# A change to a kernel

A Trainium2 kernel in raw Bass. Each change is traced through the code before it is run; then its result is given, and at the end why.

## The inputs

The reference program's inputs, by name, type and shape:

~~~text
r_dense_t: float32 [512, 256]
ids: int32 [512, 26]
tbl_0: float32 [1000, 64]
tbl_1: float32 [125000, 64]
tbl_2: float32 [1000, 64]
tbl_3: float32 [12500, 64]
tbl_4: float32 [12500, 64]
tbl_5: float32 [12500, 64]
tbl_6: float32 [1000, 64]
tbl_7: float32 [12500, 64]
tbl_8: float32 [1000, 64]
tbl_9: float32 [1250, 64]
tbl_10: float32 [125000, 64]
tbl_11: float32 [1250, 64]
tbl_12: float32 [1250, 64]
tbl_13: float32 [1000, 64]
tbl_14: float32 [1000, 64]
tbl_15: float32 [1250, 64]
tbl_16: float32 [1000, 64]
tbl_17: float32 [1250, 64]
tbl_18: float32 [125000, 64]
tbl_19: float32 [1000, 64]
tbl_20: float32 [1250, 64]
tbl_21: float32 [1000, 64]
tbl_22: float32 [12500, 64]
tbl_23: float32 [1000, 64]
tbl_24: float32 [1000, 64]
tbl_25: float32 [1000, 64]
W_top1: float32 [768, 512]
b_top1: float32 [512]
W_top2: float32 [512, 256]
b_top2: float32 [256]
W_top3: float32 [256, 1]
L0_rec_Wd: float32 [128, 256]
L0_rec_gd: float32 [128]
L0_rec_bd: float32 [128]
L0_rec_Ws: float32 [128, 64]
L0_rec_gs: float32 [128]
L0_rec_bs: float32 [128]
L0_rec_Wsi: float32 [32, 26]
L0_rec_gsi: float32 [32]
L0_rec_bsi: float32 [32]
L0_rec_Wl: float32 [512, 528]
L0_rec_gl: float32 [512]
L0_rec_bl: float32 [512]
~~~

## The kernel

This version passes the check below.

~~~python
from contextlib import ExitStack
import numpy as np
import concourse.bass as bass
from concourse import mybir
ALU = mybir.AluOpType
ACT = mybir.ActivationFunctionType
AX = mybir.AxisListType
F32 = mybir.dt.float32
I32 = mybir.dt.int32
P = 128
VOCAB = [1000, 125000, 1000, 12500, 12500, 12500, 1000, 12500, 1000, 1250, 125000, 1250, 1250, 1000,
         1000, 1250, 1000, 1250, 125000, 1000, 1250, 1000, 12500, 1000, 1000, 1000]
NF = len(VOCAB)
D = 64
EW = 128
PR = 32
B = 512
CHUNKS = B // P
HALF = P // 2
TILES = HALF * NF // P
QUARTERS = 4
QB = HALF // QUARTERS
SLOTS = CHUNKS * QUARTERS
SPAN = 6
MAXD = 512
USED = 384
DENSE = 256
H1 = 512
H2 = 256
KZ = PR * PR // P
KU = USED // P
KD = DENSE // P
EPS = 1e-5
def first_sample(t):
    return P * t // NF
def tiles_of(q):
    end = [-(-(q1 + 1) * QB * NF // P) for q1 in range(QUARTERS)]
    begin = end[q - 1] if q else 0
    return begin, end[q] - begin
def mix_parts(q):
    parts = []
    for t in range(TILES):
        lo = max(q * QB, first_sample(t))
        hi = min((q + 1) * QB, (P * (t + 1) - 1) // NF + 1)
        if lo < hi:
            parts.append((t, lo - first_sample(t), lo - q * QB, hi - lo))
    return parts
PACK = {}
for _name, _width in (("eye", P), ("ws", EW), ("wsi", PR), ("gsi", PR), ("bsi", PR), ("gs", 1), ("gd", 1), ("bd", 1),
                      ("gl", USED // P), ("bl", USED // P), ("b1", H1 // P), ("b2", H2 // P), ("w3", H2 // P)):
    _at = max([end for _, end in PACK.values()], default=0)
    PACK[_name] = (_at, _at + _width)
PACKED = max(end for _, end in PACK.values())
def tower(nc, table, ids, offs, small, mixw, dense_t, wd_t, wl, w1, w2, out):
    with ExitStack() as ctx:
        def sb(name, shape, dt=F32):
            return ctx.enter_context(nc.sbuf_tensor(name, shape, dt))
        def psum(name, shape):
            return ctx.enter_context(nc.psum_tensor(name, shape, F32))
        def sem(name):
            return ctx.enter_context(nc.semaphore(name))
        turn_ps = psum("turn_ps", [P, 512])
        quad_ps = psum("quad_ps", [P, 512])
        mix_ps = psum("mix_ps", [P, 512])
        dots_ps = psum("dots_ps", [P, 512])
        proj_ps = psum("proj_ps", [P, 2, 2, 512])
        o_ps = [turn_ps[:], quad_ps[:], mix_ps[:], proj_ps[:, 0, 0, :]]
        bl_ps = mix_ps
        dense_ps = [proj_ps[:, 1, 0, :], proj_ps[:, 1, 1, :], proj_ps[:, 0, 0, :], proj_ps[:, 0, 1, :]]
        ovar_ps = proj_ps[:, 1, 0, :]
        h1_ps = [dots_ps[:], proj_ps[:, 0, 1, :], proj_ps[:, 1, 1, :], ovar_ps]
        h2_ps = o_ps[0:2]
        y_ps = o_ps[2][0:1, :]
        ids_sb = sb("ids_sb", [P, CHUNKS * TILES * 2], I32)
        offs_sb = sb("offs_sb", [P, CHUNKS * TILES * 2], I32)
        rows_sb = sb("rows_sb", [P, CHUNKS * TILES * 2], I32)
        e_rows = sb("e_rows", [P, TILES, 2 * D])
        e_unit = sb("e_unit", [P, TILES, 2 * D])
        e_cols = sb("e_cols", [P, 2, 4 * P])
        e_prod = sb("e_prod", [P, 4 * 2, D])
        var_n = sb("var_n", [P, 8])
        std_n = sb("std_n", [P, 8])
        rstd_n = sb("rstd_n", [P, 8])
        f_sb = sb("f_sb", [D + 1, 2, 2, 512])
        y_sq = sb("y_sq", [P, 2 * QB, PR])
        var_p = sb("var_p", [P, 2 * QB])
        std_p = sb("std_p", [P, 2 * QB])
        rstd_p = sb("rstd_p", [P, 2 * QB])
        y_a = sb("y_a", [P, 2 * QB, PR])
        y_b = sb("y_b", [P, 2 * QB, PR])
        feats = sb("feats", [P, 2, 2 * QB, PR + 1])
        z_mine = sb("z_mine", [P, CHUNKS, PR, PR])
        z_pairs = sb("z_pairs", [P, CHUNKS, 4, KZ, PR])
        small_sb = sb("small_sb", [P, PACKED])
        eye_sb, ws_sb, wsi_sb, gsi_sb, bsi_sb, gs_sb, gd_sb, bd_sb, gl_sb, bl_sb, b1_sb, b2_sb, w3_sb = (
            small_sb[:, begin:end] for begin, end in PACK.values())
        ones = sb("ones", [P, P])
        eps = sb("eps", [P, 1])
        mixw_sb = sb("mixw_sb", [P, TILES * SPAN, PR])
        mixw_mean = sb("mixw_mean", [P, TILES * SPAN])
        wsi_mean = sb("wsi_mean", [NF, 1])
        wsi_c = sb("wsi_c", [NF, PR])
        ws_mean = sb("ws_mean", [D, 1])
        ws_c = sb("ws_c", [D, EW])
        ws_rows = sb("ws_rows", [EW, 2, D])
        ws_grows = sb("ws_grows", [EW, D])
        gram = sb("gram", [P, P])
        proj_w = sb("proj_w", [D + 1, EW])
        dense_sb = sb("dense_sb", [P, KD, B])
        wd_sb = sb("wd_sb", [P, KD, EW])
        wd_mean = sb("wd_mean", [P, KD])
        wd_c = sb("wd_c", [P, KD, EW])
        x_sq = sb("x_sq", [P, B])
        x_std = sb("x_std", [P, B])
        x_rstd = sb("x_rstd", [P, B])
        x_unit = sb("x_unit", [P, B])
        x_sb = sb("x_sb", [P, B])
        wl_sb = sb("wl_sb", [P, KZ, MAXD])
        wl_mean = sb("wl_mean", [P, KZ])
        w1_sb = sb("w1_sb", [P, KU + KD, H1])
        w1_g = sb("w1_g", [P, KU, H1])
        b1_all = sb("b1_all", [P, H1 // P])
        w2_sb = sb("w2_sb", [P, H1 // P, H2])
        o_sq = sb("o_sq", [P, MAXD // P, B])
        o_std = sb("o_std", [P, B])
        o_rstd = sb("o_rstd", [P, B])
        h1_sum = o_sq
        z_unit = sb("z_unit", [P, KU, B])
        h1_dense = sb("h1_dense", [P, H1 // P, B])
        h1_sb = sb("h1_sb", [P, H1 // P, B])
        h2_sb = sb("h2_sb", [P, H2 // P, B])
        y_out = sb("y_out", [1, B])
        ids_in, small_in, mixw_in, dense_in = sem("ids_in"), sem("small_in"), sem("mixw_in"), sem("dense_in")
        w1_in, wl_in, w2_in, out_done = sem("w1_in"), sem("wl_in"), sem("w2_in"), sem("out_done")
        gathered = [sem(f"gathered{q}") for q in range(QUARTERS)]
        rows_ready = sem("rows_ready")
        consts = sem("consts")
        prep_dve, prep_pe, prep_act = sem("prep_dve"), sem("prep_pe"), sem("prep_act")
        turned, cols_ready, quad_done, var_ready, std_ready, unit_ready = (
            sem(n) for n in ("turned", "cols_ready", "quad_done", "var_ready", "std_ready", "unit_ready"))
        mixed, f_ready, projected, sq_ready, ssq_ready, stdp_ready = (
            sem(n) for n in ("mixed", "f_ready", "projected", "sq_ready", "ssq_ready", "stdp_ready"))
        y_ready, x_placed, dotted, z_saved, z_moved = (
            sem(n) for n in ("y_ready", "x_placed", "dotted", "z_saved", "z_moved"))
        chain = sem("chain")
        prod_done, rstdn_done, rstdp_done, y_unit, y_gained = (
            sem(n) for n in ("prod_done", "rstdn_done", "rstdp_done", "y_unit", "y_gained"))
        o_done, osq_done, ovar_done, ostd_done, zu_done = (
            sem(n) for n in ("o_done", "osq_done", "ovar_done", "ostd_done", "zu_done"))
        bl_done, b1_ready, dense_done, dense_saved, wl_mean_ready, wl_ready, w1_ready, h1_summed = (
            sem(n) for n in ("bl_done", "b1_ready", "dense_done", "dense_saved", "wl_mean_ready", "wl_ready",
                             "w1_ready", "h1_summed"))
        h1_done, h1_ready, h2_done, h2_ready, top_done, y_done = (
            sem(n) for n in ("h1_done", "h1_ready", "h2_done", "h2_ready", "top_done", "y_done"))
        block = ctx.enter_context(nc.Block())
        def slots(eng, stages, extra=()):
            latest = max(late for late, _ in stages)
            extra = dict(extra)
            def slot(chunk, q, s=None):
                for late, stage in stages:
                    if s is None or 0 <= s - late < SLOTS:
                        stage(chunk + (q - late) // QUARTERS, (q - late) % QUARTERS)
                if s in extra:
                    extra[s]()
            peeled = -(-latest // QUARTERS) * QUARTERS
            for s in range(peeled):
                slot(s // QUARTERS, s % QUARTERS, s)
            with eng.Fori(peeled // QUARTERS, CHUNKS) as chunk:
                for q in range(QUARTERS):
                    slot(chunk, q)
            for s in range(SLOTS, SLOTS + latest):
                slot(s // QUARTERS, s % QUARTERS, s)
        def wait(eng, semaphore, count):
            if not isinstance(count, int) or count > 0:
                eng.wait_ge(semaphore, count)
        @block.sync
        def _(sp):
            sp.dma_start(ids_sb[:], ids).then_inc(ids_in, 16)
            sp.dma_start(offs_sb[:], offs).then_inc(ids_in, 16)
            sp.dma_start(small_sb[:], small).then_inc(small_in, 16)
            sp.dma_start(wd_sb[:], wd_t).then_inc(dense_in, 16)
            sp.dma_start(dense_sb[:], dense_t).then_inc(dense_in, 16)
            sp.dma_start(mixw_sb[:], mixw).then_inc(mixw_in, 16)
            sp.dma_start(w1_sb[:], w1).then_inc(w1_in, 16)
            sp.dma_start(wl_sb[:], wl).then_inc(wl_in, 16)
            sp.dma_start(w2_sb[:], w2).then_inc(w2_in, 16)
            with sp.Fori(0, CHUNKS) as chunk:
                sp.wait_ge(z_saved, chunk * QUARTERS + QUARTERS)
                for k in range(4):
                    for c in range(4):
                        sp.dma_start(
                            z_pairs[PR * c:PR * (c + 1), bass.ds(chunk, 1), k, :, :],
                            z_mine[PR * k:PR * (k + 1), bass.ds(chunk, 1), KZ * c:KZ * (c + 1), :],
                        ).then_inc(z_moved, 16)
            sp.wait_ge(y_done, 1)
            sp.dma_start(out, y_out[:]).then_inc(out_done, 16)
            sp.wait_ge(out_done, 16)
        @block.gpsimd
        def _(pool):
            pool.memset(ones[:], 1.0).then_inc(consts, 1)
            pool.memset(eps[:], EPS).then_inc(consts, 1)
            pool.memset(gram[:], 0.0).then_inc(consts, 1)
            pool.wait_ge(rows_ready, 1)
            for chunk in range(CHUNKS):
                for q in range(QUARTERS):
                    wait(pool, unit_ready, QUARTERS * (chunk - 1) + q + 1)
                    t0, nt = tiles_of(q)
                    for t in range(t0, t0 + nt):
                        for ab in range(2):
                            col = (chunk * TILES + t) * 2 + ab
                            pool.indirect_dma_start(
                                out=e_rows[:, t, D * ab:D * (ab + 1)], out_offset=None, in_=table,
                                in_offset=bass.IndirectOffsetOnAxis(ap=rows_sb[:, col:col + 1], axis=0),
                            ).then_inc(gathered[q], 16)
        @block.tensor
        def _(pe):
            pe.wait_ge(small_in, 16)
            pe.wait_ge(consts, 3)
            pe.wait_ge(prep_dve, 2)
            pe.matmul(quad_ps[:, 0:PR], ones[0:NF, :], wsi_c[:], start=True, stop=True).then_inc(prep_pe, 1)
            pe.transpose(turn_ps[:, 0:D], ws_c[:], eye_sb[0:D, 0:D]).then_inc(prep_pe, 1)
            pe.wait_ge(prep_act, 2)
            pe.matmul(mix_ps[:, 0:D], ws_rows[:].rearrange("p a d -> p (a d)"), ws_rows[:, 0, :], start=True,
                      stop=True).then_inc(prep_pe, 1)
            pe.wait_ge(prep_act, 3)
            pe.transpose(dots_ps[0:D, 0:EW], ws_grows[:], eye_sb).then_inc(prep_pe, 1)
            pe.wait_ge(dense_in, 32)
            pe.wait_ge(prep_dve, 3)
            for j in range(KD):
                mm = pe.matmul(proj_ps[:, 0, 0, :], wd_c[:, j, :], dense_sb[:, j, :], start=(j == 0), stop=(j == KD - 1))
            mm.then_inc(prep_pe, 1)
            pe.wait_ge(prep_act, 4)
            pe.matmul(proj_ps[:, 0, 1, :], ones[:], x_sq[:], start=True, stop=True).then_inc(prep_pe, 1)
            pe.wait_ge(prep_act, 7)
            pe.wait_ge(prep_dve, 8)
            def top_dense():
                pe.wait_ge(w1_in, 16)
                for j in range(H1 // P):
                    for c in range(KU):
                        mm = pe.matmul(bl_ps[:, j:j + 1], w1_sb[:, c, P * j:P * (j + 1)], bl_sb[:, c:c + 1],
                                       start=(c == 0), stop=(c == KU - 1))
                mm.then_inc(bl_done, 1)
                for j in range(H1 // P):
                    for c in range(KD):
                        mm = pe.matmul(dense_ps[j], w1_sb[:, KU + c, P * j:P * (j + 1)], dense_sb[:, c, :],
                                       start=(c == 0), stop=(c == KD - 1))
                    mm.then_inc(dense_done, 1)
            def banks_back():
                pe.wait_ge(b1_ready, 1)
                pe.wait_ge(dense_saved, H1 // P)
            def turn(chunk, q):
                t0, nt = tiles_of(q)
                s = chunk * QUARTERS + q
                pe.wait_ge(gathered[q], chunk * (32 * nt) + 32 * nt)
                wait(pe, cols_ready, s)
                for t in range(nt):
                    mm = pe.transpose(turn_ps[:, P * t:P * (t + 1)], e_rows[:, t0 + t, :], eye_sb)
                mm.then_inc(turned, 1)
            def mix(chunk, q):
                s = chunk * QUARTERS + q
                pe.wait_ge(unit_ready, s + 1)
                wait(pe, f_ready, 2 * s)
                for n, (t, lo, at, number) in enumerate(mix_parts(q)):
                    mm = pe.matmul(mix_ps[:, PR * at:PR * (at + number)], e_unit[:, t, :],
                                   mixw_sb[:, SPAN * t + lo:SPAN * t + lo + number, :].rearrange("k b p -> k (b p)"),
                                   start=(n == 0), stop=(n == len(mix_parts(q)) - 1), skip_group_check=True)
                mm.then_inc(mixed, 1)
            def quad(chunk, q):
                _, nt = tiles_of(q)
                s = chunk * QUARTERS + q
                pe.wait_ge(cols_ready, s + 1)
                wait(pe, var_ready, s)
                for t in range(nt):
                    mm = pe.matmul(quad_ps[:, P * t:P * (t + 1)], e_cols[:, q % 2, P * t:P * (t + 1)], gram[:],
                                   start=True, stop=True)
                mm.then_inc(quad_done, 1)
            def dots(chunk, q):
                s = chunk * QUARTERS + q
                pe.wait_ge(y_ready, s + 1)
                pe.wait_ge(x_placed, s + 1)
                wait(pe, z_saved, s)
                for g in range(2 * QB // 4):
                    for k in range(4):
                        f = feats[:, q % 2, 4 * g + k, :]
                        mm = pe.matmul(dots_ps[PR * k:PR * (k + 1), PR * g:PR * (g + 1)], f[:, 1:PR + 1], f[:, 0:PR],
                                       start=True, stop=True)
                mm.then_inc(dotted, 1)
            def project(chunk, q):
                s = chunk * QUARTERS + q
                wait(pe, y_ready, s - 1)
                for ab in range(2):
                    pe.wait_ge(f_ready, 2 * s + ab + 1)
                    pe.matmul(proj_ps[:, q % 2, ab, :], proj_w[:], f_sb[:, q % 2, ab, :], start=True,
                              stop=True).then_inc(projected, 1)
            def chunks_o(j, first, number):
                for c in range(KZ):
                    mm = pe.matmul(o_ps[j][:, P * first:P * (first + number)], wl_sb[:, c, P * j:P * (j + 1)],
                                   z_pairs[:, first:first + number, :, c, :].rearrange("p s k g -> p (s k) g"),
                                   start=(c == 0), stop=(c == KZ - 1))
                return mm
            def early_o(j):
                if j == 0:
                    pe.wait_ge(wl_ready, 1)
                    pe.wait_ge(z_moved, 16 * 16 * (CHUNKS - 1))
                    pe.wait_ge(cols_ready, SLOTS)
                if j == 1:
                    pe.wait_ge(var_ready, SLOTS)
                if j == 2:
                    pe.wait_ge(f_ready, 2 * SLOTS)
                chunks_o(j, 0, CHUNKS - 1)
            slots(pe, [(1, quad), (2, mix), (0, turn), (4, dots), (2, project)],
                  extra=[(0, top_dense), (1, banks_back)] + [(SLOTS + 1 + j, lambda j=j: early_o(j)) for j in range(3)])
            pe.wait_ge(y_unit, SLOTS)
            chunks_o(3, 0, CHUNKS - 1)
            pe.wait_ge(z_moved, 16 * 16 * CHUNKS)
            for j in range(MAXD // P):
                chunks_o(j, CHUNKS - 1, 1).then_inc(o_done, 1)
            for j in range(MAXD // P):
                pe.wait_ge(osq_done, j + 1)
                mm = pe.matmul(ovar_ps, ones[:], o_sq[:, j, :], start=(j == 0), stop=(j == MAXD // P - 1))
            mm.then_inc(ovar_done, 1)
            pe.wait_ge(z_saved, SLOTS)
            pe.wait_ge(w1_ready, 1)
            pe.wait_ge(w2_in, 16)
            for j in range(H1 // P):
                if j == H1 // P - 1:
                    pe.wait_ge(ostd_done, 1)
                for c in range(KU):
                    pe.wait_ge(zu_done, c + 1)
                    mm = pe.matmul(h1_ps[j], w1_g[:, c, P * j:P * (j + 1)], z_unit[:, c, :], start=(c == 0),
                                   stop=(c == KU - 1))
                mm.then_inc(h1_done, 1)
            for c in range(H1 // P):
                pe.wait_ge(h1_ready, c + 1)
                for j in range(H2 // P):
                    mm = pe.matmul(h2_ps[j], w2_sb[:, c, P * j:P * (j + 1)], h1_sb[:, c, :], start=(c == 0),
                                   stop=(c == H1 // P - 1), skip_group_check=True)
                    if c == H1 // P - 1:
                        mm.then_inc(h2_done, 1)
            for c in range(H2 // P):
                pe.wait_ge(h2_ready, c + 1)
                mm = pe.matmul(y_ps, w3_sb[:, c:c + 1], h2_sb[:, c, :], start=(c == 0), stop=(c == H2 // P - 1))
            mm.then_inc(top_done, 1)
        @block.scalar
        def _(act):
            act.wait_ge(small_in, 16)
            act.wait_ge(consts, 3)
            act.wait_ge(prep_pe, 1)
            for half in range(2):
                for ab in range(2):
                    last = act.copy(f_sb[D:D + 1, half, ab, :].rearrange("p (b q) -> p b q", q=PR),
                                    quad_ps[D:D + 1, 0:PR].unsqueeze(1).to_broadcast([1, QB, PR]))
            last.then_inc(prep_act, 1)
            act.wait_ge(prep_pe, 2)
            act.copy(ws_rows[:], turn_ps[:, 0:D].unsqueeze(1).to_broadcast([P, 2, D])).then_inc(prep_act, 1)
            act.activation(ws_grows[:], turn_ps[:, 0:D], ACT.Copy, scale=gs_sb[:, 0:1]).then_inc(prep_act, 1)
            act.wait_ge(prep_pe, 5)
            act.activation(x_sq[:], proj_ps[:, 0, 0, :], ACT.Square).then_inc(prep_act, 1)
            act.wait_ge(prep_pe, 6)
            act.activation(x_std[:], proj_ps[:, 0, 1, :], ACT.Sqrt, bias=eps[:, 0:1], scale=1.0 / EW).then_inc(prep_act, 1)
            act.wait_ge(prep_pe, 3)
            act.copy(gram[0:D, 0:D], mix_ps[0:D, 0:D])
            act.copy(gram[D:P, D:P], mix_ps[D:P, 0:D]).then_inc(prep_act, 1)
            act.wait_ge(prep_pe, 4)
            act.copy(proj_w[D:D + 1, :], ws_sb[D:D + 1, :])
            act.copy(proj_w[0:D, :], dots_ps[0:D, 0:EW]).then_inc(prep_act, 1)
            def square(chunk, q):
                s = chunk * QUARTERS + q
                act.wait_ge(projected, 2 * s + 2)
                wait(act, ssq_ready, s)
                act.activation(y_sq[:].rearrange("p b q -> p (b q)"),
                               proj_ps[:, q % 2, :, :].rearrange("p a n -> p (a n)"), ACT.Square).then_inc(sq_ready, 1)
            def save_cols(chunk, q):
                _, nt = tiles_of(q)
                s = chunk * QUARTERS + q
                act.wait_ge(turned, s + 1)
                wait(act, quad_done, s - 1)
                act.copy(e_cols[:, q % 2, 0:P * nt], turn_ps[:, 0:P * nt]).then_inc(cols_ready, 1)
            def save_f(chunk, q):
                s = chunk * QUARTERS + q
                act.wait_ge(mixed, s + 1)
                wait(act, projected, 2 * s - 2)
                for ab in range(2):
                    act.copy(f_sb[0:D, q % 2, ab, :], mix_ps[D * ab:D * (ab + 1), :]).then_inc(f_ready, 1)
            def root_n(chunk, q):
                s = chunk * QUARTERS + q
                act.wait_ge(var_ready, s + 1)
                act.activation(std_n[:], var_n[:], ACT.Sqrt, bias=eps[:, 0:1], scale=1.0 / EW).then_inc(std_ready, 1)
            def root_p(chunk, q):
                s = chunk * QUARTERS + q
                act.wait_ge(ssq_ready, s + 1)
                act.activation(std_p[:], var_p[:], ACT.Sqrt, bias=eps[:, 0:1], scale=1.0 / PR).then_inc(stdp_ready, 1)
            def place_x(chunk, q):
                s = chunk * QUARTERS + q
                act.wait_ge(prep_dve, 8)
                wait(act, dotted, s - 1)
                x = x_sb[:].rearrange("p (s k q a i) -> p s k q a i", s=CHUNKS, k=4, q=QUARTERS, a=2)
                for ab in range(2):
                    src = x[:, bass.ds(chunk, 1), :, q, ab, :].rearrange("p s k i -> p (s i) k")
                    last = act.copy(feats[:, q % 2, QB * ab:QB * (ab + 1), 0].rearrange("p (i k) -> p i k", k=4), src)
                last.then_inc(x_placed, 1)
            def save_z(chunk, q):
                s = chunk * QUARTERS + q
                act.wait_ge(dotted, s + 1)
                n = 2 * QB // 4
                act.copy(z_mine[:, bass.ds(chunk, 1), :, n * q:n * (q + 1)].rearrange("p s c g -> p (s c) g"),
                         dots_ps[:, 0:PR * n].rearrange("p (g c) -> p c g", c=PR)).then_inc(z_saved, 1)
            def save_dense():
                act.wait_ge(b1_ready, 1)
                for j in range(H1 // P):
                    act.wait_ge(dense_done, j + 1)
                    act.activation(h1_dense[:, j, :], dense_ps[j], ACT.Identity,
                                   bias=b1_all[:, j:j + 1]).then_inc(dense_saved, 1)
            def centre_wl():
                act.wait_ge(wl_mean_ready, 1)
                for c in range(KZ):
                    last = act.activation(wl_sb[:, c, :], wl_sb[:, c, :], ACT.Identity, bias=wl_mean[:, c:c + 1])
                last.then_inc(wl_ready, 1)
            def gain_w1():
                for c in range(KU):
                    last = act.activation(w1_g[:, c, :], w1_sb[:, c, :], ACT.Copy, scale=gl_sb[:, c:c + 1])
                last.then_inc(w1_ready, 1)
            slots(act, [(3, square), (3, root_p), (2, save_f), (1, root_n), (0, save_cols), (3, place_x), (4, save_z)],
                  extra=[(0, save_dense), (2, centre_wl), (3, gain_w1)])
            for j in range(MAXD // P):
                act.wait_ge(o_done, j + 1)
                act.activation(o_sq[:, j, :], o_ps[j], ACT.Square).then_inc(osq_done, 1)
            act.wait_ge(ovar_done, 1)
            act.activation(o_std[:], ovar_ps, ACT.Sqrt, bias=eps[:, 0:1], scale=1.0 / MAXD).then_inc(ostd_done, 1)
            for j in range(H1 // P):
                act.wait_ge(h1_summed, j + 1)
                act.activation(h1_sb[:, j, :], h1_sum[:, j, :], ACT.Relu).then_inc(h1_ready, 1)
            for j in range(H2 // P):
                act.wait_ge(h2_done, j + 1)
                act.activation(h2_sb[:, j, :], h2_ps[j], ACT.Relu, bias=b2_sb[:, j:j + 1]).then_inc(h2_ready, 1)
            act.wait_ge(top_done, 1)
            act.copy(y_out[:], y_ps).then_inc(y_done, 1)
        @block.vector
        def _(dve):
            links = [0]
            def link(instruction):
                links[0] += 1
                instruction.then_inc(chain, 1)
                dve.wait_ge(chain, links[0])
            def centre(out, in_, mean, width):
                link(dve.tensor_reduce(mean, in_, AX.X, ALU.add))
                link(dve.tensor_scalar(mean, mean, 1.0 / width, None, ALU.mult))
                return dve.tensor_tensor(out, in_, mean.unsqueeze(2).to_broadcast(list(in_.shape)), ALU.subtract)
            dve.wait_ge(ids_in, 32)
            dve.tensor_tensor(rows_sb[:], ids_sb[:], offs_sb[:], ALU.add).then_inc(rows_ready, 1)
            dve.wait_ge(small_in, 16)
            centre(ws_c[:].unsqueeze(1), ws_sb[0:D, :].unsqueeze(1), ws_mean[:], EW).then_inc(prep_dve, 1)
            centre(wsi_c[:].unsqueeze(1), wsi_sb[0:NF, :].unsqueeze(1), wsi_mean[:], PR).then_inc(prep_dve, 1)
            dve.wait_ge(dense_in, 32)
            centre(wd_c[:], wd_sb[:], wd_mean[:], EW).then_inc(prep_dve, 1)
            dve.wait_ge(mixw_in, 16)
            centre(mixw_sb[:], mixw_sb[:], mixw_mean[:], PR).then_inc(prep_dve, 1)
            dve.wait_ge(prep_act, 5)
            dve.reciprocal(x_rstd[:], x_std[:]).then_inc(prep_dve, 1)
            dve.wait_ge(prep_dve, 5)
            dve.tensor_tensor(x_unit[:], proj_ps[:, 0, 0, :], x_rstd[:], ALU.mult).then_inc(prep_dve, 1)
            dve.wait_ge(prep_dve, 6)
            dve.tensor_scalar(x_sb[:], x_unit[:], gd_sb[:, 0:1], bd_sb[:, 0:1], ALU.mult, ALU.add).then_inc(prep_dve, 1)
            dve.memset(var_n[:], 1.0).then_inc(prep_dve, 1)
            dve.wait_ge(prep_dve, 8)
            def variance_p(chunk, q):
                s = chunk * QUARTERS + q
                dve.wait_ge(sq_ready, s + 1)
                wait(dve, stdp_ready, s)
                dve.tensor_reduce(var_p[:], y_sq[:], AX.X, ALU.add).then_inc(ssq_ready, 1)
            def variance_n(chunk, q):
                t0, nt = tiles_of(q)
                s = chunk * QUARTERS + q
                dve.wait_ge(quad_done, s + 1)
                wait(dve, std_ready, s)
                dve.wait_ge(gathered[q], chunk * (32 * nt) + 32 * nt)
                dve.tensor_tensor(e_prod[:, 0:2 * nt, :].rearrange("p a d -> p (a d)"), quad_ps[:, 0:P * nt],
                                  e_rows[:, t0:t0 + nt, :].rearrange("p t d -> p (t d)"), ALU.mult).then_inc(prod_done, 1)
                dve.wait_ge(prod_done, s + 1)
                dve.tensor_reduce(var_n[:, 0:2 * nt], e_prod[:, 0:2 * nt, :], AX.X, ALU.add).then_inc(var_ready, 1)
            def norm_p(chunk, q):
                s = chunk * QUARTERS + q
                wide = [P, 2 * QB, PR]
                dve.wait_ge(stdp_ready, s + 1)
                dve.reciprocal(rstd_p[:], std_p[:]).then_inc(rstdp_done, 1)
                dve.wait_ge(rstdp_done, s + 1)
                dve.tensor_tensor(y_a[:], proj_ps[:, q % 2, :, :].rearrange("p a (b q) -> p (a b) q", q=PR),
                                  rstd_p[:].unsqueeze(2).to_broadcast(wide), ALU.mult).then_inc(y_unit, 1)
                dve.wait_ge(y_unit, s + 1)
                dve.tensor_tensor(y_b[:], y_a[:], gsi_sb.unsqueeze(1).to_broadcast(wide), ALU.mult).then_inc(y_gained, 1)
                dve.wait_ge(y_gained, s + 1)
                wait(dve, dotted, s - 1)
                dve.tensor_tensor(feats[:, q % 2, :, 1:PR + 1], y_b[:], bsi_sb.unsqueeze(1).to_broadcast(wide),
                                  ALU.add).then_inc(y_ready, 1)
            def norm_n(chunk, q):
                t0, nt = tiles_of(q)
                s = chunk * QUARTERS + q
                dve.wait_ge(std_ready, s + 1)
                dve.reciprocal(rstd_n[:], std_n[:]).then_inc(rstdn_done, 1)
                dve.wait_ge(rstdn_done, s + 1)
                wait(dve, mixed, s - QUARTERS + 1 + (q < QUARTERS - 1))
                dve.tensor_tensor(e_unit[:, t0:t0 + nt, :].rearrange("p t (a d) -> p (t a) d", d=D),
                                  e_rows[:, t0:t0 + nt, :].rearrange("p t (a d) -> p (t a) d", d=D),
                                  rstd_n[:, 0:2 * nt].unsqueeze(2).to_broadcast([P, 2 * nt, D]),
                                  ALU.mult).then_inc(unit_ready, 1)
            def sum_b1():
                dve.wait_ge(bl_done, 1)
                dve.tensor_tensor(b1_all[:], bl_ps[:, 0:H1 // P], b1_sb, ALU.add).then_inc(b1_ready, 1)
            def mean_wl():
                dve.wait_ge(wl_in, 16)
                link(dve.tensor_reduce(wl_mean[:], wl_sb[:], AX.X, ALU.add))
                dve.tensor_scalar(wl_mean[:], wl_mean[:], -1.0 / MAXD, None, ALU.mult).then_inc(wl_mean_ready, 1)
            slots(dve, [(3, variance_p), (1, variance_n), (3, norm_p), (1, norm_n)],
                  extra=[(0, sum_b1), (1, mean_wl)])
            dve.wait_ge(ostd_done, 1)
            link(dve.reciprocal(o_rstd[:], o_std[:]))
            for c in range(KU):
                dve.wait_ge(o_done, c + 1)
                dve.tensor_tensor(z_unit[:, c, :], o_ps[c], o_rstd[:], ALU.mult).then_inc(zu_done, 1)
            for j in range(H1 // P):
                dve.wait_ge(h1_done, j + 1)
                dve.tensor_tensor(h1_sum[:, j, :], h1_ps[j], h1_dense[:, j, :], ALU.add).then_inc(h1_summed, 1)
def kernel(**inputs):
    import concourse.bacc as bacc
    from concourse.bass_utils import run_bass_kernel_spmd
    a = {k: np.asarray(v) for k, v in inputs.items()}
    def by_partition(m):
        return np.ascontiguousarray(m.reshape(-1, P, m.shape[1]).transpose(1, 0, 2))
    def columns(v):
        return np.ascontiguousarray(v.reshape(-1, P).T)
    order = np.arange(B).reshape(CHUNKS, 2, QUARTERS, QB // 4, 4).transpose(0, 4, 2, 1, 3).reshape(-1)
    small = np.zeros((P, PACKED), np.float32)
    def put(name, v):
        begin, end = PACK[name]
        small[:v.shape[0], begin:end] = v
    put("eye", np.eye(P, dtype=np.float32))
    put("ws", np.concatenate([a["L0_rec_Ws"].T, a["L0_rec_bs"][None]]))
    put("wsi", a["L0_rec_Wsi"].T)
    put("gsi", np.broadcast_to(a["L0_rec_gsi"], (P, PR)))
    put("bsi", np.broadcast_to(a["L0_rec_bsi"], (P, PR)))
    put("gs", columns(a["L0_rec_gs"]))
    put("gd", columns(a["L0_rec_gd"]))
    put("bd", columns(a["L0_rec_bd"]))
    put("gl", columns(a["L0_rec_gl"][:USED]))
    put("bl", columns(a["L0_rec_bl"][:USED]))
    put("b1", columns(a["b_top1"]))
    put("b2", columns(a["b_top2"]))
    put("w3", columns(a["W_top3"][:, 0]))
    row = np.arange(TILES * P).reshape(TILES, P)
    sample, feature = row // NF, row % NF
    starts = np.concatenate([[0], np.cumsum(VOCAB)[:-1]]).astype(np.int32)
    offs = np.broadcast_to(starts[feature].T[:, None, :, None], (P, CHUNKS, TILES, 2)).reshape(P, -1)
    ids = a["ids"].reshape(CHUNKS, 2, TILES, P).transpose(3, 0, 2, 1).reshape(P, -1)
    mixw = np.zeros((P, TILES, SPAN, PR), np.float32)
    for t in range(TILES):
        mixw[np.arange(P), t, sample[t] - first_sample(t)] = a["L0_rec_Wsi"].T[feature[t]]
    wl = np.zeros((4, PR, KZ, MAXD), np.float32)
    for c in range(PR):
        for p in range(c, PR):
            wl[c // KZ, p, c % KZ] = a["L0_rec_Wl"][:, (p + 1) * p // 2 + c]
    w1 = a["W_top1"]
    arrays = {
        "table": np.concatenate([a[f"tbl_{n}"] for n in range(NF)]),
        "ids": np.ascontiguousarray(ids),
        "offs": np.ascontiguousarray(offs),
        "small": small,
        "mixw": mixw.reshape(P, TILES * SPAN, PR),
        "dense_t": by_partition(np.ascontiguousarray(a["r_dense_t"][order].T)),
        "wd_t": by_partition(np.ascontiguousarray(a["L0_rec_Wd"].T)),
        "wl": wl.reshape(P, KZ, MAXD),
        "w1": by_partition(np.concatenate([w1[:USED], w1[MAXD:]])),
        "w2": by_partition(a["W_top2"]),
    }
    nc = bacc.Bacc("TRN2", target_bir_lowering=False, num_devices=1)
    args = [nc.dram_tensor(f"{name}_dram", v.shape, mybir.dt.from_np(v.dtype), kind="ExternalInput").ap()
            for name, v in arrays.items()]
    args.append(nc.dram_tensor("out_dram", (1, B), F32, kind="ExternalOutput").ap())
    tower(nc, *args)
    r = run_bass_kernel_spmd(nc, [{f"{name}_dram": v for name, v in arrays.items()}], core_ids=[0])
    y = np.empty((B, 1), np.float32)
    y[order, 0] = r.results[0]["out_dram"][0]
    return y
~~~

## The check

Each version is built for the chip and then run in the instruction-level simulator with its race detector on. The run must end, and the outputs must be finite and agree with the reference within bounds. A version can fail by a data race, a semaphore race, a deadlock, NaN or inf, wrong values, a read of memory that it has not written, or a refusal by the build. The simulator fills memory that was never written with NaN and refuses most reads of bytes that still belong to an earlier tile.

## Change 1, to the kernel above

~~~diff
--- before.py
+++ after.py
@@ -51,7 +51,7 @@
     _at = max([end for _, end in PACK.values()], default=0)
     PACK[_name] = (_at, _at + _width)
 PACKED = max(end for _, end in PACK.values())
-def tower(nc, table, ids, offs, small, mixw, dense_t, wd_t, wl, w1, w2, out):
+def tower(nc, table, ids, offs, small, row_w, owner, dense_t, wd_t, wl, w1, w2, out):
     with ExitStack() as ctx:
         def sb(name, shape, dt=F32):
             return ctx.enter_context(nc.sbuf_tensor(name, shape, dt))
@@ -65,12 +65,12 @@
         dots_ps = psum("dots_ps", [P, 512])
         proj_ps = psum("proj_ps", [P, 2, 2, 512])
         o_ps = [turn_ps[:], quad_ps[:], mix_ps[:], proj_ps[:, 0, 0, :]]
-        bl_ps = mix_ps
-        dense_ps = [proj_ps[:, 1, 0, :], proj_ps[:, 1, 1, :], proj_ps[:, 0, 0, :], proj_ps[:, 0, 1, :]]
+        bl_ps = dots_ps
+        dense_ps = [proj_ps[:, 1, 0, :], proj_ps[:, 1, 1, :], dots_ps[:], dots_ps[:]]
         ovar_ps = proj_ps[:, 1, 0, :]
-        h1_ps = [dots_ps[:], proj_ps[:, 0, 1, :], proj_ps[:, 1, 1, :], ovar_ps]
-        h2_ps = o_ps[0:2]
-        y_ps = o_ps[2][0:1, :]
+        h1_ps = [dots_ps[:], proj_ps[:, 0, 1, :], proj_ps[:, 1, 1, :], o_ps[0]]
+        h2_ps = o_ps[1:3]
+        y_ps = o_ps[3][0:1, :]
         ids_sb = sb("ids_sb", [P, CHUNKS * TILES * 2], I32)
         offs_sb = sb("offs_sb", [P, CHUNKS * TILES * 2], I32)
         rows_sb = sb("rows_sb", [P, CHUNKS * TILES * 2], I32)
@@ -96,8 +96,10 @@
             small_sb[:, begin:end] for begin, end in PACK.values())
         ones = sb("ones", [P, P])
         eps = sb("eps", [P, 1])
-        mixw_sb = sb("mixw_sb", [P, TILES * SPAN, PR])
-        mixw_mean = sb("mixw_mean", [P, TILES * SPAN])
+        mixw_sb = sb("mixw_sb", [P, TILES, SPAN, PR])
+        row_w_sb = sb("row_w_sb", [P, TILES, PR])
+        row_w_mean = sb("row_w_mean", [P, TILES])
+        owner_sb = sb("owner_sb", [P, TILES, SPAN])
         wsi_mean = sb("wsi_mean", [NF, 1])
         wsi_c = sb("wsi_c", [NF, PR])
         ws_mean = sb("ws_mean", [D, 1])
@@ -125,10 +127,11 @@
         o_std = sb("o_std", [P, B])
         o_rstd = sb("o_rstd", [P, B])
         h1_sum = o_sq
-        z_unit = sb("z_unit", [P, KU, B])
+        o_sb = sb("o_sb", [P, KU, B])
         h1_dense = sb("h1_dense", [P, H1 // P, B])
         h1_sb = sb("h1_sb", [P, H1 // P, B])
         h2_sb = sb("h2_sb", [P, H2 // P, B])
+        h1_unit = h1_sb
         y_out = sb("y_out", [1, B])
         ids_in, small_in, mixw_in, dense_in = sem("ids_in"), sem("small_in"), sem("mixw_in"), sem("dense_in")
         w1_in, wl_in, w2_in, out_done = sem("w1_in"), sem("wl_in"), sem("w2_in"), sem("out_done")
@@ -145,8 +148,9 @@
         chain = sem("chain")
         prod_done, rstdn_done, rstdp_done, y_unit, y_gained = (
             sem(n) for n in ("prod_done", "rstdn_done", "rstdp_done", "y_unit", "y_gained"))
-        o_done, osq_done, ovar_done, ostd_done, zu_done = (
-            sem(n) for n in ("o_done", "osq_done", "ovar_done", "ostd_done", "zu_done"))
+        o_done, osq_done, ovar_done, ostd_done, o_saved, z_by_act, z_by_dve, x_ready = (
+            sem(n) for n in ("o_done", "osq_done", "ovar_done", "ostd_done", "o_saved", "z_by_act", "z_by_dve",
+                             "x_ready"))
         bl_done, b1_ready, dense_done, dense_saved, wl_mean_ready, wl_ready, w1_ready, h1_summed = (
             sem(n) for n in ("bl_done", "b1_ready", "dense_done", "dense_saved", "wl_mean_ready", "wl_ready",
                              "w1_ready", "h1_summed"))
@@ -173,6 +177,12 @@
         def wait(eng, semaphore, count):
             if not isinstance(count, int) or count > 0:
                 eng.wait_ge(semaphore, count)
+        def move_last(copy, blocks):
+            for k, c in blocks:
+                last = copy(z_pairs[PR * c:PR * (c + 1), CHUNKS - 1, k, :, :],
+                            z_mine[PR * k:PR * (k + 1), CHUNKS - 1, KZ * c:KZ * (c + 1), :])
+            return last
+        blocks = [(k, c) for k in range(4) for c in range(4)]
         @block.sync
         def _(sp):
             sp.dma_start(ids_sb[:], ids).then_inc(ids_in, 16)
@@ -180,11 +190,12 @@
             sp.dma_start(small_sb[:], small).then_inc(small_in, 16)
             sp.dma_start(wd_sb[:], wd_t).then_inc(dense_in, 16)
             sp.dma_start(dense_sb[:], dense_t).then_inc(dense_in, 16)
-            sp.dma_start(mixw_sb[:], mixw).then_inc(mixw_in, 16)
+            sp.dma_start(row_w_sb[:], row_w).then_inc(mixw_in, 16)
+            sp.dma_start(owner_sb[:], owner).then_inc(mixw_in, 16)
             sp.dma_start(w1_sb[:], w1).then_inc(w1_in, 16)
             sp.dma_start(wl_sb[:], wl).then_inc(wl_in, 16)
             sp.dma_start(w2_sb[:], w2).then_inc(w2_in, 16)
-            with sp.Fori(0, CHUNKS) as chunk:
+            with sp.Fori(0, CHUNKS - 1) as chunk:
                 sp.wait_ge(z_saved, chunk * QUARTERS + QUARTERS)
                 for k in range(4):
                     for c in range(4):
@@ -229,25 +240,31 @@
             for j in range(KD):
                 mm = pe.matmul(proj_ps[:, 0, 0, :], wd_c[:, j, :], dense_sb[:, j, :], start=(j == 0), stop=(j == KD - 1))
             mm.then_inc(prep_pe, 1)
-            pe.wait_ge(prep_act, 4)
+            pe.wait_ge(prep_act, 6)
             pe.matmul(proj_ps[:, 0, 1, :], ones[:], x_sq[:], start=True, stop=True).then_inc(prep_pe, 1)
-            pe.wait_ge(prep_act, 7)
-            pe.wait_ge(prep_dve, 8)
-            def top_dense():
+            def top_dense(j):
+                for c in range(KD):
+                    mm = pe.matmul(dense_ps[j], w1_sb[:, KU + c, P * j:P * (j + 1)], dense_sb[:, c, :],
+                                   start=(c == 0), stop=(c == KD - 1))
+                mm.then_inc(dense_done, 1)
+            def top_early():
                 pe.wait_ge(w1_in, 16)
                 for j in range(H1 // P):
                     for c in range(KU):
                         mm = pe.matmul(bl_ps[:, j:j + 1], w1_sb[:, c, P * j:P * (j + 1)], bl_sb[:, c:c + 1],
                                        start=(c == 0), stop=(c == KU - 1))
                 mm.then_inc(bl_done, 1)
-                for j in range(H1 // P):
-                    for c in range(KD):
-                        mm = pe.matmul(dense_ps[j], w1_sb[:, KU + c, P * j:P * (j + 1)], dense_sb[:, c, :],
-                                       start=(c == 0), stop=(c == KD - 1))
-                    mm.then_inc(dense_done, 1)
-            def banks_back():
+                top_dense(0)
+                top_dense(1)
+                pe.wait_ge(x_ready, 1)
+            def top_middle():
                 pe.wait_ge(b1_ready, 1)
-                pe.wait_ge(dense_saved, H1 // P)
+                top_dense(2)
+                pe.wait_ge(dense_saved, 2)
+            def top_late():
+                pe.wait_ge(dense_saved, 3)
+                top_dense(3)
+                pe.wait_ge(dense_saved, 4)
             def turn(chunk, q):
                 t0, nt = tiles_of(q)
                 s = chunk * QUARTERS + q
@@ -262,7 +279,7 @@
                 wait(pe, f_ready, 2 * s)
                 for n, (t, lo, at, number) in enumerate(mix_parts(q)):
                     mm = pe.matmul(mix_ps[:, PR * at:PR * (at + number)], e_unit[:, t, :],
-                                   mixw_sb[:, SPAN * t + lo:SPAN * t + lo + number, :].rearrange("k b p -> k (b p)"),
+                                   mixw_sb[:, t, lo:lo + number, :].rearrange("k b p -> k (b p)"),
                                    start=(n == 0), stop=(n == len(mix_parts(q)) - 1), skip_group_check=True)
                 mm.then_inc(mixed, 1)
             def quad(chunk, q):
@@ -309,27 +326,30 @@
                     pe.wait_ge(f_ready, 2 * SLOTS)
                 chunks_o(j, 0, CHUNKS - 1)
             slots(pe, [(1, quad), (2, mix), (0, turn), (4, dots), (2, project)],
-                  extra=[(0, top_dense), (1, banks_back)] + [(SLOTS + 1 + j, lambda j=j: early_o(j)) for j in range(3)])
+                  extra=[(1, top_early), (2, top_middle), (3, top_late)] + [(SLOTS + 1, lambda: early_o(0)), (SLOTS + 2, lambda: early_o(1)),
+                                                                      (SLOTS + 3, lambda: early_o(2))])
             pe.wait_ge(y_unit, SLOTS)
             chunks_o(3, 0, CHUNKS - 1)
-            pe.wait_ge(z_moved, 16 * 16 * CHUNKS)
+            pe.wait_ge(z_by_act, 1)
+            pe.wait_ge(z_by_dve, 1)
             for j in range(MAXD // P):
                 chunks_o(j, CHUNKS - 1, 1).then_inc(o_done, 1)
-            for j in range(MAXD // P):
+            def add_squares(j):
                 pe.wait_ge(osq_done, j + 1)
-                mm = pe.matmul(ovar_ps, ones[:], o_sq[:, j, :], start=(j == 0), stop=(j == MAXD // P - 1))
-            mm.then_inc(ovar_done, 1)
+                return pe.matmul(ovar_ps, ones[:], o_sq[:, j, :], start=(j == 0), stop=(j == MAXD // P - 1))
+            for j in range(MAXD // P - 1):
+                add_squares(j)
             pe.wait_ge(z_saved, SLOTS)
             pe.wait_ge(w1_ready, 1)
             pe.wait_ge(w2_in, 16)
             for j in range(H1 // P):
-                if j == H1 // P - 1:
-                    pe.wait_ge(ostd_done, 1)
                 for c in range(KU):
-                    pe.wait_ge(zu_done, c + 1)
-                    mm = pe.matmul(h1_ps[j], w1_g[:, c, P * j:P * (j + 1)], z_unit[:, c, :], start=(c == 0),
+                    pe.wait_ge(o_saved, c + 1)
+                    mm = pe.matmul(h1_ps[j], w1_g[:, c, P * j:P * (j + 1)], o_sb[:, c, :], start=(c == 0),
                                    stop=(c == KU - 1))
                 mm.then_inc(h1_done, 1)
+                if j == 0:
+                    add_squares(MAXD // P - 1).then_inc(ovar_done, 1)
             for c in range(H1 // P):
                 pe.wait_ge(h1_ready, c + 1)
                 for j in range(H2 // P):
@@ -343,8 +363,9 @@
             mm.then_inc(top_done, 1)
         @block.scalar
         def _(act):
+            act.wait_ge(consts, 3)
+            act.activation(x_std[:, 0:1], eps[:, 0:1], ACT.Sqrt)
             act.wait_ge(small_in, 16)
-            act.wait_ge(consts, 3)
             act.wait_ge(prep_pe, 1)
             for half in range(2):
                 for ab in range(2):
@@ -354,16 +375,16 @@
             act.wait_ge(prep_pe, 2)
             act.copy(ws_rows[:], turn_ps[:, 0:D].unsqueeze(1).to_broadcast([P, 2, D])).then_inc(prep_act, 1)
             act.activation(ws_grows[:], turn_ps[:, 0:D], ACT.Copy, scale=gs_sb[:, 0:1]).then_inc(prep_act, 1)
-            act.wait_ge(prep_pe, 5)
-            act.activation(x_sq[:], proj_ps[:, 0, 0, :], ACT.Square).then_inc(prep_act, 1)
-            act.wait_ge(prep_pe, 6)
-            act.activation(x_std[:], proj_ps[:, 0, 1, :], ACT.Sqrt, bias=eps[:, 0:1], scale=1.0 / EW).then_inc(prep_act, 1)
             act.wait_ge(prep_pe, 3)
             act.copy(gram[0:D, 0:D], mix_ps[0:D, 0:D])
             act.copy(gram[D:P, D:P], mix_ps[D:P, 0:D]).then_inc(prep_act, 1)
             act.wait_ge(prep_pe, 4)
             act.copy(proj_w[D:D + 1, :], ws_sb[D:D + 1, :])
             act.copy(proj_w[0:D, :], dots_ps[0:D, 0:EW]).then_inc(prep_act, 1)
+            act.wait_ge(prep_pe, 5)
+            act.activation(x_sq[:], proj_ps[:, 0, 0, :], ACT.Square).then_inc(prep_act, 1)
+            act.wait_ge(prep_pe, 6)
+            act.activation(x_std[:], proj_ps[:, 0, 1, :], ACT.Sqrt, bias=eps[:, 0:1], scale=1.0 / EW).then_inc(prep_act, 1)
             def square(chunk, q):
                 s = chunk * QUARTERS + q
                 act.wait_ge(projected, 2 * s + 2)
@@ -392,7 +413,7 @@
                 act.activation(std_p[:], var_p[:], ACT.Sqrt, bias=eps[:, 0:1], scale=1.0 / PR).then_inc(stdp_ready, 1)
             def place_x(chunk, q):
                 s = chunk * QUARTERS + q
-                act.wait_ge(prep_dve, 8)
+                act.wait_ge(x_ready, 1)
                 wait(act, dotted, s - 1)
                 x = x_sb[:].rearrange("p (s k q a i) -> p s k q a i", s=CHUNKS, k=4, q=QUARTERS, a=2)
                 for ab in range(2):
@@ -405,9 +426,9 @@
                 n = 2 * QB // 4
                 act.copy(z_mine[:, bass.ds(chunk, 1), :, n * q:n * (q + 1)].rearrange("p s c g -> p (s c) g"),
                          dots_ps[:, 0:PR * n].rearrange("p (g c) -> p c g", c=PR)).then_inc(z_saved, 1)
-            def save_dense():
+            def save_dense(first, number):
                 act.wait_ge(b1_ready, 1)
-                for j in range(H1 // P):
+                for j in range(first, first + number):
                     act.wait_ge(dense_done, j + 1)
                     act.activation(h1_dense[:, j, :], dense_ps[j], ACT.Identity,
                                    bias=b1_all[:, j:j + 1]).then_inc(dense_saved, 1)
@@ -421,7 +442,10 @@
                     last = act.activation(w1_g[:, c, :], w1_sb[:, c, :], ACT.Copy, scale=gl_sb[:, c:c + 1])
                 last.then_inc(w1_ready, 1)
             slots(act, [(3, square), (3, root_p), (2, save_f), (1, root_n), (0, save_cols), (3, place_x), (4, save_z)],
-                  extra=[(0, save_dense), (2, centre_wl), (3, gain_w1)])
+                  extra=[(2, lambda: save_dense(0, 2)), (3, lambda: save_dense(2, 2)), (SLOTS, centre_wl),
+                         (SLOTS + 1, gain_w1)])
+            act.wait_ge(z_saved, SLOTS)
+            move_last(act.copy, blocks[9:]).then_inc(z_by_act, 1)
             for j in range(MAXD // P):
                 act.wait_ge(o_done, j + 1)
                 act.activation(o_sq[:, j, :], o_ps[j], ACT.Square).then_inc(osq_done, 1)
@@ -453,16 +477,12 @@
             centre(wsi_c[:].unsqueeze(1), wsi_sb[0:NF, :].unsqueeze(1), wsi_mean[:], PR).then_inc(prep_dve, 1)
             dve.wait_ge(dense_in, 32)
             centre(wd_c[:], wd_sb[:], wd_mean[:], EW).then_inc(prep_dve, 1)
-            dve.wait_ge(mixw_in, 16)
-            centre(mixw_sb[:], mixw_sb[:], mixw_mean[:], PR).then_inc(prep_dve, 1)
-            dve.wait_ge(prep_act, 5)
-            dve.reciprocal(x_rstd[:], x_std[:]).then_inc(prep_dve, 1)
-            dve.wait_ge(prep_dve, 5)
-            dve.tensor_tensor(x_unit[:], proj_ps[:, 0, 0, :], x_rstd[:], ALU.mult).then_inc(prep_dve, 1)
-            dve.wait_ge(prep_dve, 6)
-            dve.tensor_scalar(x_sb[:], x_unit[:], gd_sb[:, 0:1], bd_sb[:, 0:1], ALU.mult, ALU.add).then_inc(prep_dve, 1)
-            dve.memset(var_n[:], 1.0).then_inc(prep_dve, 1)
-            dve.wait_ge(prep_dve, 8)
+            dve.memset(var_n[:], 1.0)
+            dve.wait_ge(mixw_in, 32)
+            link(centre(row_w_sb[:], row_w_sb[:], row_w_mean[:], PR))
+            wide = [P, TILES, SPAN, PR]
+            dve.tensor_tensor(mixw_sb[:], row_w_sb[:].unsqueeze(2).to_broadcast(wide),
+                              owner_sb[:].unsqueeze(3).to_broadcast(wide), ALU.mult).then_inc(prep_dve, 1)
             def variance_p(chunk, q):
                 s = chunk * QUARTERS + q
                 dve.wait_ge(sq_ready, s + 1)
@@ -503,7 +523,11 @@
                                   e_rows[:, t0:t0 + nt, :].rearrange("p t (a d) -> p (t a) d", d=D),
                                   rstd_n[:, 0:2 * nt].unsqueeze(2).to_broadcast([P, 2 * nt, D]),
                                   ALU.mult).then_inc(unit_ready, 1)
-            def sum_b1():
+            def finish_x():
+                dve.wait_ge(prep_act, 7)
+                link(dve.reciprocal(x_rstd[:], x_std[:]))
+                link(dve.tensor_tensor(x_unit[:], proj_ps[:, 0, 0, :], x_rstd[:], ALU.mult))
+                dve.tensor_scalar(x_sb[:], x_unit[:], gd_sb[:, 0:1], bd_sb[:, 0:1], ALU.mult, ALU.add).then_inc(x_ready, 1)
                 dve.wait_ge(bl_done, 1)
                 dve.tensor_tensor(b1_all[:], bl_ps[:, 0:H1 // P], b1_sb, ALU.add).then_inc(b1_ready, 1)
             def mean_wl():
@@ -511,15 +535,18 @@
                 link(dve.tensor_reduce(wl_mean[:], wl_sb[:], AX.X, ALU.add))
                 dve.tensor_scalar(wl_mean[:], wl_mean[:], -1.0 / MAXD, None, ALU.mult).then_inc(wl_mean_ready, 1)
             slots(dve, [(3, variance_p), (1, variance_n), (3, norm_p), (1, norm_n)],
-                  extra=[(0, sum_b1), (1, mean_wl)])
+                  extra=[(1, finish_x), (3, mean_wl)])
+            dve.wait_ge(z_saved, SLOTS)
+            move_last(dve.tensor_copy, blocks[:9]).then_inc(z_by_dve, 1)
+            for c in range(KU):
+                dve.wait_ge(o_done, c + 1)
+                dve.tensor_copy(o_sb[:, c, :], o_ps[c]).then_inc(o_saved, 1)
             dve.wait_ge(ostd_done, 1)
             link(dve.reciprocal(o_rstd[:], o_std[:]))
-            for c in range(KU):
-                dve.wait_ge(o_done, c + 1)
-                dve.tensor_tensor(z_unit[:, c, :], o_ps[c], o_rstd[:], ALU.mult).then_inc(zu_done, 1)
             for j in range(H1 // P):
                 dve.wait_ge(h1_done, j + 1)
-                dve.tensor_tensor(h1_sum[:, j, :], h1_ps[j], h1_dense[:, j, :], ALU.add).then_inc(h1_summed, 1)
+                link(dve.tensor_tensor(h1_unit[:, j, :], h1_ps[j], o_rstd[:], ALU.mult))
+                dve.tensor_tensor(h1_sum[:, j, :], h1_unit[:, j, :], h1_dense[:, j, :], ALU.add).then_inc(h1_summed, 1)
 def kernel(**inputs):
     import concourse.bacc as bacc
     from concourse.bass_utils import run_bass_kernel_spmd
@@ -551,9 +578,9 @@
     starts = np.concatenate([[0], np.cumsum(VOCAB)[:-1]]).astype(np.int32)
     offs = np.broadcast_to(starts[feature].T[:, None, :, None], (P, CHUNKS, TILES, 2)).reshape(P, -1)
     ids = a["ids"].reshape(CHUNKS, 2, TILES, P).transpose(3, 0, 2, 1).reshape(P, -1)
-    mixw = np.zeros((P, TILES, SPAN, PR), np.float32)
-    for t in range(TILES):
-        mixw[np.arange(P), t, sample[t] - first_sample(t)] = a["L0_rec_Wsi"].T[feature[t]]
+    row_w = a["L0_rec_Wsi"].T[feature].transpose(1, 0, 2)
+    first = np.array([first_sample(t) for t in range(TILES)])[:, None]
+    owner = ((sample - first)[:, :, None] == np.arange(SPAN)).astype(np.float32).transpose(1, 0, 2)
     wl = np.zeros((4, PR, KZ, MAXD), np.float32)
     for c in range(PR):
         for p in range(c, PR):
@@ -564,7 +591,8 @@
         "ids": np.ascontiguousarray(ids),
         "offs": np.ascontiguousarray(offs),
         "small": small,
-        "mixw": mixw.reshape(P, TILES * SPAN, PR),
+        "row_w": np.ascontiguousarray(row_w),
+        "owner": np.ascontiguousarray(owner),
         "dense_t": by_partition(np.ascontiguousarray(a["r_dense_t"][order].T)),
         "wd_t": by_partition(np.ascontiguousarray(a["L0_rec_Wd"].T)),
         "wl": wl.reshape(P, KZ, MAXD),
~~~

### Trace

1. Hunks in order.
- `row_w`, `owner` replace `mixw`. `bl_ps`, `dense_ps[2]`, `dense_ps[3]` move to `dots_ps`; `h1_ps[3]` = `turn_ps`; `h2_ps` = `quad_ps`, `mix_ps`; `y_ps` = `proj_ps[:,0,0]`.
- `mixw_sb` is 4-D; new `row_w_sb`, `row_w_mean`, `owner_sb`, `o_sb`; `h1_unit = h1_sb`; new semaphores `o_saved`, `z_by_act`, `z_by_dve`, `x_ready`.
- `move_last` copies chunk 3 of `z_mine` by engines; SP loads two tensors on `mixw_in` and loops over 3 chunks.
- PE: `prep_act` 4 becomes 6; waits `prep_act, 7` and `prep_dve, 8` are removed; `top_early/middle/late` follow slots 1, 2, 3; the tail uses `o_sb`.
- ACT: a warm-up `Sqrt` into `x_std[:, 0:1]`; prologue reordered; `place_x` waits `x_ready`; `save_dense(0,2)` after slot 2, `save_dense(2,2)` after slot 3; `centre_wl`, `gain_w1` at 16, 17; tail copies and unchanged squares.
- DVE: `mixw_sb` built on chip; `memset(var_n)` loses its increment; `finish_x` after slot 1, `mean_wl` after slot 3; tail copies `o_ps[c]` to `o_sb`.
- Host: `row_w`, `owner`.

2. Prologue counts. `prep_act`: f_sb row 1, `ws_rows` 2, `ws_grows` 3, `gram` 4, `proj_w` 5, `x_sq` 6, `x_std` 7. PE waits 6 before reading `x_sq`; `finish_x` waits 7. `prep_dve` ends at 4; the highest wait is 3. With `prep_act, 7` gone, is `turn_ps`, `mix_ps`, `gram` or `proj_w` exposed? All are covered by increments 2 to 5, and PE has seen 6. `mixw_in` gets two DMAs and the wait is for the full 32.

3. `mixw_sb` without `prep_dve, 8`. `mix(0,0)` waits `unit_ready >= 1`, incremented by `norm_n`, a later DVE instruction. The Trainium skill (PSUM) states that the VectorE queue is strict FIFO, and `link` waits follow in between; no semaphore names the write directly. This is noted as a possible report.

4. Slot schedule. PE `latest` = 4, so slots 0 to 3 are peeled and extras 1, 2, 3 fire there. PE order: slot 0 turn0; slot 1 quad0, turn1, `top_early`; slot 2 quad1, mix0, turn2, project0, `top_middle`; slot 3 quad2, mix1, turn3, project1, `top_late`; slot 4 quad3, mix2, turn4, dots0, project2.
ACT: slot 0 cols0; slot 1 root_n0, cols1; slot 2 save_f0, root_n1, cols2, `save_dense(0,2)`; slot 3 square0, root_p0, save_f1, root_n2, cols3, place_x0, `save_dense(2,2)`.
DVE: slot 1 variance_n0, norm_n0, `finish_x`; slot 2 variance_n1, norm_n1; slot 3 variance_p0, variance_n2, norm_p0, norm_n2, `mean_wl`.

5. Does the peeled part deadlock? `top_early` ends on `x_ready >= 1`; `finish_x` needs norm_n0, which needs root_n0, which needs `var_ready` 1 from quad0, issued earlier. `b1_ready` needs `bl_done`, issued before PE's wait. `top_middle` waits `dense_saved >= 2`: ACT slot 2 needs mix0, variance_n1 (quad1) and turn2, all issued before. Slot 3: save_f1 needs mix1, whose `unit_ready` 2 comes from norm_n1; root_n2 needs variance_n2, behind variance_p0, which needs square0 and project0. cols3 needs turn3. project1 needs `f_ready` 4 from save_f1, available. `top_late`: `dense_saved` 3 needs `dense_done` 3 from `top_middle`; then `top_dense(3)` gives 4 and ACT gives `dense_saved` 4. No cycle appears.

6. Banks in the peeled part. `bl_ps` in `dots_ps`: earlier read for `proj_w` covered by `prep_act` 6. `top_dense(2)` overwrites it after `b1_ready`; `top_dense(3)` after `dense_saved` 3; dots0 after 4. project0 writes `proj_ps[:,0]` after `x_ready`, which follows the linked `x_unit` read and the `x_std` read. project1 writes `proj_ps[:,1]` after `dense_saved` 2. Each reuse has its wait.

7. Warm-up write. `x_std[:, 0:1]` is written with no increment, and `x_std[:]` is rewritten later on ACT, write after write on one FIFO queue with many waited instructions between. `memset(var_n)` is followed by a `link` on DVE, and root_n0 waits `var_ready` 1. Both are noted as possible reports.

8. `move_last`. Operands are 32 partitions starting at `32*c` (output) and `32*k` (input), one SBUF input each, dim 0 stepping one row. Both engines wait `z_saved >= 16`. DVE takes blocks 0 to 8, ACT 9 to 15, disjoint (k, c) destinations. SP moves 3 × 16 DMAs = 768 counts, equal to `16 * 16 * (CHUNKS - 1)`. PE waits both flags. `early_o(0)` after slot 17 needs `wl_ready`: `centre_wl` after ACT slot 16 needs only `mean_wl`. Consistent.

9. Tail readers of `o_ps`. PE: `chunks_o(j, CHUNKS - 1, 1).then_inc(o_done, 1)` for j = 0..3. ACT: `act.wait_ge(o_done, j + 1)` then `act.activation(o_sq[:, j, :], o_ps[j], ACT.Square)`. DVE now: `dve.wait_ge(o_done, c + 1)` then `dve.tensor_copy(o_sb[:, c, :], o_ps[c])` for c = 0..2. Before the change DVE's read of `o_ps[c]` stood behind `dve.wait_ge(ostd_done, 1)`, which follows `ovar_done` and therefore all four squares. That wait now comes after the copies. Does anything else separate the two readers? For c = 0: DVE's last waits are `z_saved` 16 and `o_done` 1; ACT's are the same. `z_saved` 16 precedes the squares in ACT order, so it says nothing of them; ACT waits on no `o_saved`. Both engines are released by the same increment and read all 128 partitions of bank `turn_ps`. The same holds for `quad_ps` at `o_done` 2 and `mix_ps` at 3. The Trainium skill (PSUM) states that any two engines on one bank and quadrant at once raise a collision, a ScalarE read against a VectorE read included. The pair is unordered on every schedule: a PSUM bank conflict.

10. Remaining tail. `h1_ps[3]` = `turn_ps` is written after `o_saved` 1 and `osq_done` 3. `add_squares(3)` continues the `ovar_ps` group after `h1_ps[0]`, a different bank, so its bits stay. `h1_sum` = `o_sq` is written after `ostd_done`. `h1_unit[:, j]` is read by the add that increments `h1_summed`, before the Relu rewrites it. `h2_ps` and `y_ps` follow `h1_ready`, behind all squares and copies. Scaling by `o_rstd` after the matmul is per column and equivalent. `row_w` centred times `owner`: the old centring of zero rows gave zero, so values match. No `h1_done` cycle: `ovar_done` follows j = 0 only.

11. Ranking. The doubts of steps 3 and 7 come earlier but are only possible and would be data races too. The unordered ACT and DVE reads of `turn_ps`, `quad_ps` and `mix_ps` in step 9 are certain from the printed lines. The forecast is a data race reported as a PSUM bank conflict at the first `o_done` release.

Verdict before the run: it fails with a data race (chance of passing: 14 in 100).

### Result

The version failed with a data race.

~~~text
PsumBankConflict: PSUM bank conflict (core 0): Activation READ(turn_ps) and the earlier DVE READ(turn_ps) both use PSUM bank 0, partitions 0-31, and nothing orders them: the earlier instruction is DVE instruction #175 and engine Activation is only synchronized with DVE instructions through #174.
Prior Instruction I-1861 : DVE TensorCopy wait:S[o_done]>=1 out=[dt.float32@o_sb_set:[[1536, 128], [1, 512]]] in=[dt.float32@turn_ps_set:[[512, 128], [1, 512]]]  update:S[o_saved]++1
Current Instruction I-1564 : ACT Activation wait:S[o_done]>=1 out=[dt.float32@o_sq_set:[[2048, 128], [1, 512]]] in=[dt.float32@turn_ps_set:[[512, 128], [1, 512]], 0, 1, 0] func=ActivationFunctionType.Square  update:S[osq_done]++1
~~~

## Trying a fix

Step 9 found it: `Activation READ(turn_ps)` and DVE instruction #175, both released by `o_done` 1, share bank 0; Activation is synchronized only through #174. DVE must wait on `osq_done` per copy, covering `quad_ps` and `mix_ps` too, while all copies stay before `ostd_done`.

~~~diff
--- before.py
+++ after.py
@@ -541,4 +541,5 @@
             for c in range(KU):
                 dve.wait_ge(o_done, c + 1)
+                dve.wait_ge(osq_done, c + 1)
                 dve.tensor_copy(o_sb[:, c, :], o_ps[c]).then_inc(o_saved, 1)
             dve.wait_ge(ostd_done, 1)
~~~

`osq_done` c + 1 comes from the square that read `o_ps[c]`, so each copy starts after that read. The squares wait only on `o_done`, never on `o_saved`, so no cycle forms. `h1_ps[3]`, `h2_ps` and `y_ps` still follow both readers. The tail beyond these copies has not been shown to run; the `ovar_ps` group left open across the first `h1_ps` group is the remaining risk, in separate banks and therefore small. Chance of passing: 88 in 100.

The patched version passed the check.

The run confirms the added wait: copy c starts after square c, on all three shared banks; no chip run was made. This is a cure. It gives up the overlap of a bank's square with its copy; copy c may still run beside square c + 1. "DVE must wait on `osq_done`" is too strong: ACT could instead wait on `o_saved` for those squares. The open `ovar_ps` group raised no report.

## Why change 1 failed

The Trainium skill, "PSUM — Partial Sum Buffer", gives the rule: two engines may not access one bank and quadrant at once, even read against read. Before the change, `dve.wait_ge(ostd_done, 1)` stood ahead of DVE's reads and followed all four squares. On a chip, that page says, such a collision raises an error status and colliding reads mostly return wrong data.

The trace in hindsight. Step 9 decided it. One detail of step 3 is false: no `link` call stands between the write of `mixw_sb` and the `unit_ready` increment of the first `norm_n`. DVE's waits on its own work there are `prod_done` and `rstdn_done`.

The doubts of steps 3 and 7 (`mixw_sb` without the `prep_dve, 8` wait, the warm-up write to `x_std[:, 0:1]`, the uncounted `memset(var_n)`) were not reported. The patched version leaves those lines as they are and passed the detector, which settles nothing about the chip. The report names only the pair on `turn_ps`; the added wait orders the pairs on `quad_ps` and `mix_ps` as well.

To carry over. When a change moves a PSUM access ahead of a wait, list every engine that reads or writes that bank and check that semaphores order each pair of accesses by two engines to the same quadrant of it. A ScalarE read and a VectorE read released by the same producer increment can collide even though neither writes.
